# Value-projection pieces spread over the early steps, with retuned tensor-engine filler matmuls

A Trainium2 kernel in raw Bass, reviewed for correctness before it was run.

## The reference

~~~python
import numpy as np
import jax
import jax.numpy as jnp
def _softmax(x, axis=-1):
    return jax.nn.softmax(x, axis=axis)
def _gelu(x):
    return jax.nn.gelu(x, approximate=True)
def _silu(x):
    return jax.nn.silu(x)
def _sigmoid(x):
    return jax.nn.sigmoid(x)
def _layernorm(x, axis=-1, eps=1e-05):
    m = jnp.mean(x, axis=axis, keepdims=True)
    v = jnp.var(x, axis=axis, keepdims=True)
    return (x - m) / jnp.sqrt(v + eps)
def _scatter_add(tgt, idx, src, axis=0):
    return tgt.at[idx].add(src)
def _segment_sum(src, seg, n):
    return jax.ops.segment_sum(src, seg, n)
kernel_name = 'mk_xattn_ffn_d1_seqx_r8_addac0'
def setup_inputs(seed: int=0):
    np.random.seed(seed)
    _w = jnp.asarray
    def _rec_inputs():
        import jax
        import jax.numpy as jnp
        _rk = jax.random.key(seed)
        x = -0.0002928 + 1 * jax.random.normal(jax.random.fold_in(_rk, 1), (16, 256, 128), jnp.float32)
        _lenS = 256 - jax.random.randint(jax.random.fold_in(_rk, 7), (16,), 0, max(1, 256 // 4) + 1, jnp.int32)
        _lenS2 = 64 - jax.random.randint(jax.random.fold_in(_rk, 8), (16,), 0, max(1, 64 // 4) + 1, jnp.int32)
        _ctx_1024P = jax.random.normal(jax.random.fold_in(_rk, 11), (16, 16, 128), jnp.float32)
        _ctx_1024c = jax.random.dirichlet(jax.random.fold_in(_rk, 511), 0.3 * jnp.ones((16,), jnp.float32), (16, 64))
        _ctx_1024t = jnp.einsum('bsk,bkd->bsd', _ctx_1024c, _ctx_1024P)
        _ctx_1024t = _ctx_1024t * jax.lax.rsqrt(jnp.mean(jnp.square(_ctx_1024t)) + 1e-12) * 0.953939
        ctx_1024 = -1.39393e-06 + 0.999914 * (_ctx_1024t + 0.3 * jax.random.normal(jax.random.fold_in(_rk, 611), (16, 64, 128), jnp.float32))
        return (x, ctx_1024)
    x, ctx_1024 = _rec_inputs()
    def _L0_xattn_setup():
        import jax, jax.numpy as jnp
        import numpy as np
        EMBED_DIM = 128
        NUM_HEADS = 16
        HEAD_DIM = EMBED_DIM // NUM_HEADS
        B, NQ, K = (2, 256, 256)
        key = jax.random.key(seed)
        ks = jax.random.split(key, 11)
        s = 1.0 / np.sqrt(EMBED_DIM)
        return {'Q_input': jax.random.normal(ks[0], (B, NQ, EMBED_DIM), jnp.float32), 'K_input': jax.random.normal(ks[1], (B, K, EMBED_DIM), jnp.float32), 'V_input': jax.random.normal(ks[2], (B, K, EMBED_DIM), jnp.float32), 'Wq': jax.random.normal(ks[3], (EMBED_DIM, EMBED_DIM), jnp.float32) * s, 'bq': jnp.zeros((EMBED_DIM,), jnp.float32), 'Wk': jax.random.normal(ks[4], (EMBED_DIM, EMBED_DIM), jnp.float32) * s, 'bk': jnp.zeros((EMBED_DIM,), jnp.float32), 'Wv': jax.random.normal(ks[5], (EMBED_DIM, EMBED_DIM), jnp.float32) * s, 'bv': jnp.zeros((EMBED_DIM,), jnp.float32), 'Wo': jax.random.normal(ks[6], (EMBED_DIM, EMBED_DIM), jnp.float32) * s, 'bo': jnp.zeros((EMBED_DIM,), jnp.float32)}
    _L0_xattn_all = _L0_xattn_setup()
    _L0_xattn_in = {k: v for k, v in _L0_xattn_all.items() if k in ('Wq', 'bq', 'Wk', 'bk', 'Wv', 'bv', 'Wo', 'bo')}
    del _L0_xattn_all
    def _L0_ffn_setup():
        import jax, jax.numpy as jnp
        import numpy as np
        D_MODEL = 128
        D_FF = 512
        NUM_EXPERTS = 8
        B, N = (16, 128)
        key = jax.random.key(seed)
        ks = jax.random.split(key, 7)
        s_in = 1.0 / np.sqrt(D_MODEL)
        s_ff = 1.0 / np.sqrt(D_FF)
        return {'x': jax.random.normal(ks[0], (B, N, D_MODEL), dtype=jnp.float32), 'Wr': jax.random.uniform(ks[1], (D_MODEL, NUM_EXPERTS), jnp.float32, -s_in, s_in), 'br': jax.random.uniform(ks[2], (NUM_EXPERTS,), jnp.float32, -s_in, s_in), 'W1': jax.random.uniform(ks[3], (NUM_EXPERTS, D_MODEL, D_FF), jnp.float32, -s_in, s_in), 'b1': jax.random.uniform(ks[4], (NUM_EXPERTS, D_FF), jnp.float32, -s_in, s_in), 'W2': jax.random.uniform(ks[5], (NUM_EXPERTS, D_FF, D_MODEL), jnp.float32, -s_ff, s_ff), 'b2': jax.random.uniform(ks[6], (NUM_EXPERTS, D_MODEL), jnp.float32, -s_ff, s_ff)}
    _L0_ffn_all = _L0_ffn_setup()
    _L0_ffn_in = {k: v for k, v in _L0_ffn_all.items() if k in ('Wr', 'br', 'W1', 'b1', 'W2', 'b2')}
    del _L0_ffn_all
    return {'x': x, 'ctx_1024': ctx_1024, 'L0_xattn_Wq': _L0_xattn_in['Wq'], 'L0_xattn_bq': _L0_xattn_in['bq'], 'L0_xattn_Wk': _L0_xattn_in['Wk'], 'L0_xattn_bk': _L0_xattn_in['bk'], 'L0_xattn_Wv': _L0_xattn_in['Wv'], 'L0_xattn_bv': _L0_xattn_in['bv'], 'L0_xattn_Wo': _L0_xattn_in['Wo'], 'L0_xattn_bo': _L0_xattn_in['bo'], 'L0_ffn_Wr': _L0_ffn_in['Wr'], 'L0_ffn_br': _L0_ffn_in['br'], 'L0_ffn_W1': _L0_ffn_in['W1'], 'L0_ffn_b1': _L0_ffn_in['b1'], 'L0_ffn_W2': _L0_ffn_in['W2'], 'L0_ffn_b2': _L0_ffn_in['b2']}
def reference(x, ctx_1024, L0_xattn_Wq, L0_xattn_bq, L0_xattn_Wk, L0_xattn_bk, L0_xattn_Wv, L0_xattn_bv, L0_xattn_Wo, L0_xattn_bo, L0_ffn_Wr, L0_ffn_br, L0_ffn_W1, L0_ffn_b1, L0_ffn_W2, L0_ffn_b2):
    import jax
    import jax.numpy as jnp
    def _L0_xattn_ref(Q_input, K_input, V_input, Wq, bq, Wk, bk, Wv, bv, Wo, bo):
        import jax, jax.numpy as jnp
        import numpy as np
        EMBED_DIM = 128
        NUM_HEADS = 16
        HEAD_DIM = EMBED_DIM // NUM_HEADS
        B, NQ, K = (2, 256, 256)
        b, n_q, _ = Q_input.shape
        k = K_input.shape[1]
        Q = Q_input @ Wq.T + bq
        Kp = K_input @ Wk.T + bk
        V = V_input @ Wv.T + bv
        Q = Q.reshape(b, n_q, NUM_HEADS, HEAD_DIM).transpose(0, 2, 1, 3)
        Kp = Kp.reshape(b, k, NUM_HEADS, HEAD_DIM).transpose(0, 2, 1, 3)
        V = V.reshape(b, k, NUM_HEADS, HEAD_DIM).transpose(0, 2, 1, 3)
        scores = jnp.einsum('bhqd,bhkd->bhqk', Q, Kp) / jnp.sqrt(jnp.float32(HEAD_DIM))
        weights = jax.nn.softmax(scores, axis=-1)
        attn = jnp.einsum('bhqk,bhkd->bhqd', weights, V)
        attn = attn.transpose(0, 2, 1, 3).reshape(b, n_q, EMBED_DIM)
        return attn @ Wo.T + bo
    def _L0_ffn_ref(x, Wr, br, W1, b1, W2, b2):
        import jax, jax.numpy as jnp
        import numpy as np
        D_MODEL = 128
        D_FF = 512
        NUM_EXPERTS = 8
        B, N = (16, 128)
        scores = jnp.einsum('bh,he->be', x.mean(axis=1), Wr) + br
        top1 = jnp.argmax(scores, axis=-1)
        w1 = W1[top1]
        c1 = b1[top1]
        w2 = W2[top1]
        c2 = b2[top1]
        h = jax.nn.relu(jnp.einsum('bnh,bhf->bnf', x, w1) + c1[:, None, :])
        out = jnp.einsum('bnf,bfh->bnh', h, w2) + c2[:, None, :]
        return out
    x = x + _L0_xattn_ref(_layernorm(x, axis=-1), ctx_1024, ctx_1024, L0_xattn_Wq, L0_xattn_bq, L0_xattn_Wk, L0_xattn_bk, L0_xattn_Wv, L0_xattn_bv, L0_xattn_Wo, L0_xattn_bo)
    x = x + _L0_ffn_ref(_layernorm(x, axis=-1), L0_ffn_Wr, L0_ffn_br, L0_ffn_W1, L0_ffn_b1, L0_ffn_W2, L0_ffn_b2)
    return x
_drawn_inputs = setup_inputs
def setup_inputs(seed=0):
    import zlib
    import numpy as np
    out = dict(_drawn_inputs(seed))
    spreads = {'L0_xattn_bq': (0.0, 0.1),
     'L0_xattn_bk': (0.0, 0.8),
     'L0_xattn_bv': (0.0, 0.1),
     'L0_xattn_bo': (0.0, 0.1)}
    factors = {'L0_ffn_b1': 3.152}
    for name, (base, spread) in spreads.items():
        noise = np.random.default_rng([zlib.crc32(name.encode()), seed]).standard_normal(out[name].shape)
        drawn = base * np.exp(spread * noise) if base else spread * noise
        out[name] = jnp.asarray(drawn.astype(out[name].dtype))
    for name, factor in factors.items():
        out[name] = (out[name] * factor).astype(out[name].dtype)
    return out
~~~

## The kernel before

This version passed the check below.

Parts that the change does not touch are left out, as marked.

~~~python
import numpy as np
import concourse.bass as bass
from concourse import mybir
from contextlib import ExitStack
F32 = mybir.dt.float32
F32R = mybir.dt.float32r
U32 = mybir.dt.uint32
ALU = mybir.AluOpType
ACT = mybir.ActivationFunctionType
AX_X = mybir.AxisListType.X
P = 128
HEADS = 16
SLOTS = 4
EPS = 1e-5
_WIDTHS = [("ident", P), ("wq_t", P), ("wk_t", P), ("wr", 8), ("bq_col", 1), ("bk_col", 1), ("head_mask", SLOTS),
           ("half_mask", 2), ("max_rows", 2), ("v_fill", 32), ("wv_t", P), ("wo_t", P),
           ("bv_rep", P), ("bo_row", P), ("br_row", 8)]
COL = {}
_at = 0
for _name, _w in _WIDTHS:
    COL[_name] = (_at, _at + _w)
    _at += _w
CONST_W = _at
FIRST_W = COL["wv_t"][0]
def xattn_moe_kernel(nc, x, ctx_t, consts, experts, out):
    B, TOK, D = x.shape
    KEYS = ctx_t.shape[2]
    QT = TOK // P
    HD = D // HEADS
    FC = 4
    F = FC * P
    NE = experts.shape[0]
    HALF = P // 2
    GROUPS = 4
    PAIRS = HEADS // 2
    SCALE = 1.0 / float(np.sqrt(np.float32(HD)))
    assert D == P and QT == 2 and 2 * KEYS == P and HD == 8 and SLOTS == 4 and B == 16
    with ExitStack() as ctx:
        def sb(name, shape, dt=F32):
            return ctx.enter_context(nc.sbuf_tensor(name, shape, dt))
        def psum(name):
            return ctx.enter_context(nc.psum_tensor(name, [P, 2, TOK], F32))
        def sem(name):
            return ctx.enter_context(nc.semaphore(name))
        QB = 3
# ... lines 46 to 67 left out
        k_parts = sb("k_parts", [P, 2, B * KEYS], F32R)
        k_stack = sb("k_stack", [P, SLOTS, B * KEYS])
        k_all = sb("k_all", [P, SLOTS, B * KEYS], F32R)
        k_diag = sb("k_diag", [P, SLOTS, B, 2, KEYS], F32R)
        v_all = sb("v_all", [P, B, PAIRS, 2 * HD, 2])
        negmax = sb("negmax", [P, 2, QT, HEADS])
        negmax_t = sb("negmax_t", [HEADS, 2, TOK], F32R)
        probs_t = sb("probs_t", [P, PAIRS, TOK])
        heads_sb = sb("heads_sb", [P, 2, TOK])
        numer = sb("numer", [P, 2, TOK])
        denom = sb("denom", [P, 2, TOK])
        inv_sum = sb("inv_sum", [P, TOK])
        attn_t = sb("attn_t", [P, TOK])
        bo_all = sb("bo_all", [P, D])
        x_bo = sb("x_bo", [P, 2, QT, D])
        x1 = sb("x1", [P, 3, QT, D])
        x1_b2 = sb("x1_b2", [P, QT, D])
        xn2 = sb("xn2", [P, 2, QT, D])
        xn2_t = sb("xn2_t", [P, 2, TOK])
        tok_sum = sb("tok_sum", [P, 2])
        route = sb("route", [1, NE])
        route_top = sb("route_top", [1, 8])
        expert_id = sb("expert_id", [1, 2, 8], U32)
        EW = F + FC + F + D
        ew = sb("ew", [P, 2, EW])
        hid_t = sb("hid_t", [P, FC, TOK])
        y_sb = sb("y_sb", [P, 2, QT, D])
        bank_a, bank_b, bank_c, bank_d, bank_e, bank_f, bank_g, bank_q = [psum(f"bank_{k}") for k in "abcdefgq"]
        MAX_BANK = [bank_a, bank_b, bank_c, bank_d]
        SCORE_BANK = [bank_e, bank_f, bank_a, bank_b]
        UP_BANK = [bank_c, bank_d]
        def const(name):
            a, b = COL[name]
            return cst[:, a:b]
        def const_col(name, k):
            a = COL[name][0] + k
            return cst[:, a:a + 1]
        def b1_of(par, c):
            return ew[:, par, F + c:F + c + 1]
        def w2_of(par, c):
            return ew[:, par, F + FC + c * D:F + FC + (c + 1) * D]
        def b2_of(par):
            return ew[:, par, F + FC + F:EW]
        def flat(bank):
            return bank.rearrange("p a t -> p (a t)")
        XLOADS = [0, 1, 2, 4, 10, B]
        PIECE = 4
        CLOADS = [0, 4, 8, B]
        STATS_AT = {-3: (0,), -2: (1,), 0: (2, 3), 1: (4, 5), 2: (6, 7), **{t: (t + 5,) for t in range(3, B - 5)}}
        SCALE_AT = {-3: ((0, 1),), -2: ((1, 2),), 0: ((2, 3),), 1: ((3, 4),), 2: ((4, 6),), 3: ((6, 8),),
                    **{t: ((t + 4, t + 5),) for t in range(4, B - 4)}}
        XN_AT = {1: (3,), 2: (4,), 3: (5,), 4: (6, 7), **{t: (t + 3,) for t in range(5, B - 3)}}
        LATE = 1
        ENDING = 2
        VLATE = 4
        FILLERS = {0: 2, 1: 2, 2: 2, 3: 2, 4: 2}
        RAMP = 5
        def late(n):
            return n < LATE
        def ending(n):
            return n >= ENDING
        ON_DVE = 2
        x_in = [sem(f"x_in{k}") for k in range(len(XLOADS) - 1)]
        cst_in = [sem(f"cst_in{k}") for k in range(2)]
        ctx_in = [sem(f"ctx_in{k}") for k in range(len(CLOADS) - 1)]
        kstack_in = [sem(f"kstack_in{k}") for k in range(3)]
        qstack_in = [sem(f"qstack_in{k}") for k in range(QB)]
        max_in = [sem(f"max_in{k}") for k in range(QB)]
        up_in = [sem(f"up_in{k}") for k in range(2)]
        down_in = [sem(f"down_in{k}") for k in range(2)]
        y_out = [sem(f"y_out{k}") for k in range(2)]
        numer_in = sem("numer_in")
        denom_in = sem("denom_in")
        qzero_done = sem("qzero_done")
        qzero_pool = sem("qzero_pool")
        klo_done = sem("klo_done")
        kall_dve = sem("kall_dve")
        kzero_dve = sem("kzero_dve")
        xn1_dve = sem("xn1_dve")
        bo_done = sem("bo_done")
        st1_raw = sem("st1_raw")
        st1_done = sem("st1_done")
        max_done = sem("max_done")
        qlo_done = sem("qlo_done")
        inv_done = sem("inv_done")
        x1_done = sem("x1_done")
        st2_raw = sem("st2_raw")
        st2_done = sem("st2_done")
        route_done = sem("route_done")
        top_done = sem("top_done")
        id_done = sem("id_done")
        y_done = sem("y_done")
        khi_done = sem("khi_done")
        kall_act = sem("kall_act")
        v_act = sem("v_act")
        xn1_act = sem("xn1_act")
        xn1t_done = sem("xn1t_done")
        qhi_done = sem("qhi_done")
        maxt_done = sem("maxt_done")
        hid_done = sem("hid_done")
        exp_done = sem("exp_done")
        heads_out = sem("heads_out")
        xn2t_done = sem("xn2t_done")
        k_proj = sem("k_proj")
        v_proj = sem("v_proj")
        bv_proj = sem("bv_proj")
        tr1_done = sem("tr1_done")
        q_proj = sem("q_proj")
        smax_done = sem("smax_done")
        tmax_done = sem("tmax_done")
# ... lines 178 to 199 left out
        STEPS = range(-3, B + 6)
        def maxt_bank(n):
            return bank_d if n < RAMP else bank_f
        def live(n):
            return 0 <= n < B
        KGROUPS = [(0, PIECE), (PIECE, 2 * PIECE), (2 * PIECE, B)]
        def k_bank(g):
            return flat(bank_f) if g == 2 else bank_g[:, 1, :]
        def k_cols(g):
            return slice(KGROUPS[g][0] * KEYS, KGROUPS[g][1] * KEYS)
# ... lines 210 to 215 left out
        def _(sp):
# ... lines 217 to 223 left out
            def stack_k(g):
                cols = k_cols(g)
                if g == 0:
                    sp.wait_ge(kzero_dve, 1)
                else:
                    sp.wait_ge(kzero_pool, 1)
                sp.wait_ge(khi_done, g + 1)
# ... lines 231 to 259 left out
            def split_heads(n):
                sp.wait_ge(heads_out, n + 1)
                if n >= 2:
                    sp.wait_ge(inv_done, n - 1)
# ... lines 264 to 282 left out
            for t in STEPS:
                if live(t - 6):
                    store_y(t - 6)
                if live(t - 2):
                    split_heads(t - 2)
                if live(t + 1) and t < RAMP:
                    stack_q_high(t + 1)
                if live(t - 4) and not late(t - 4):
                    load_expert(t - 4)
                if live(t):
                    stack_max(t)
                if live(t + 1) and t >= RAMP:
                    stack_q_high(t + 1)
                if live(t + 1):
# ... lines 297 to 312 left out
        def _(pool):
# ... lines 314 to 362 left out
            def add_bo(n):
                if n == 0:
                    pool.wait_ge(bo_done, 1)
                if n >= 2:
                    pool.wait_ge(x1_done, n - 1)
                nc.gpsimd.tensor_tensor(x_bo[:, n % 2], x_sb[:, n],
                                        bo_all[:].unsqueeze(1).to_broadcast([P, QT, D]), ALU.add
# ... lines 370 to 378 left out
                pool.wait_ge(down_in[par], 16 * (n // 2 + 1))
                if n >= 1:
                    pool.wait_ge(y_done, n)
                nc.gpsimd.tensor_tensor(x1_b2[:], x1[:, n % 3], b2_of(par).unsqueeze(1).to_broadcast([P, QT, D]),
                                        ALU.add).then_inc(x1b2_done, 1)
            pool.wait_ge(half_set, 3)
            for t in STEPS:
                if t == 0:
                    pool.wait_ge(xn1_dve, 2 * QT)
                    zero_q()
                    fill_v(0)
                    diag_k(0, 0)
                    diag_k(0, 1)
                if t == 1:
                    fill_v(1)
                if t == 2:
                    fill_v(2)
                    fill_v(3)
                if live(t - 3):
                    normalise_heads(t - 3)
                if live(t - 5) and t > RAMP:
                    add_b2(t - 5)
                for a, b in SCALE_AT.get(t, ()):
                    scale1(a, b)
                if live(t - 2):
                    add_bo(t - 2)
                if live(t - 3):
                    norm2(t - 3)
                if live(t - 5) and t <= RAMP:
                    add_b2(t - 5)
                if t == 1:
                    diag_k(1, 0)
                    diag_k(1, 1)
                if t in (5, 6, 7, 8):
                    diag_k((t - 1) // 2, (t - 1) % 2)
        @block.scalar
        def _(act):
            act.dma_start(cst[:, 0:FIRST_W], consts[:, 0:FIRST_W]).then_inc(cst_in[0], 16)
            act.dma_start(cst[:, FIRST_W:], consts[:, FIRST_W:]).then_inc(cst_in[1], 16)
            for k in (1, 2):
                some = slice(CLOADS[k], CLOADS[k + 1])
                act.dma_start(ctx_sb[:, some], ctx_t[some].rearrange("b p k -> p b k")).then_inc(ctx_in[k], 16)
            act.wait_ge(half_set, 1)
            nc.scalar.activation(table_in[:], minus_half[:], ACT.Exp)
            def high_k(g):
                act.wait_ge(k_proj, g + 1)
                nc.scalar.activation(k_parts[:, 0, k_cols(g)], k_bank(g), ACT.Identity, bias=const("bk_col")
                                     ).then_inc(khi_done, 1)
            def place_k(c, slots):
                act.wait_ge(khi_done, min(c, 2) + 1)
                for m in slots:
                    nc.scalar.activation(k_all[:, m, cols_of(c)], k_parts[:, 0, cols_of(c)].bitcast(F32), ACT.Copy,
                                         scale=const_col("head_mask", m)).then_inc(kall_act, 1)
            def v_of(c):
                act.wait_ge(v_proj, max(c + 1, 4) if c >= 2 else c + 1)
                act.wait_ge(vfill_done, c + 1)
                for h in range(2):
                    rows = slice(HALF * h, HALF * (h + 1))
                    mine = v_all[rows, PIECE * c:PIECE * (c + 1)].rearrange("p b c r k -> p (b c) r k")
                    nc.scalar.copy(mine[:, :, HD * h:HD * (h + 1), 0],
                                   v_bank(c)[rows].rearrange("p (c d) -> p c d", d=HD)).then_inc(v_act, 1)
            def normalise_x(n):
                act.wait_ge(shift1_done, n + 1 - ON_DVE)
                for q in range(QT):
                    nc.scalar.activation(xn1[:, n, q, :], x_sb[:, n, q, :], ACT.Identity, bias=shift1[:, n, q, :],
                                         scale=rstd1[:, n, q, :]).then_inc(xn1_act, 1)
            def high_q(n):
                par = n % 2
                act.wait_ge(q_proj, n + 1)
                if n >= 2:
                    act.wait_ge(qstack_in[(n - 2) % QB], 48 * ((n - 2) // QB + 1))
                    act.wait_ge(smax_done, n - 1)
                nc.scalar.activation(q_parts[:, par, 0, :], bank_q[:, 1, :], ACT.Identity,
                                     bias=const("bq_col")).then_inc(qhi_done, 1)
            def exp_group(n, g):
                act.wait_ge(s_done, GROUPS * n + g + 1)
                if g == 0 and n >= 1:
                    act.wait_ge(pv_done, n)
                nc.scalar.activation(probs_t[:, 2 * g:2 * g + 2, :], SCORE_BANK[g][:], ACT.Exp,
                                     scale=SCALE).then_inc(exp_done, 1)
            def copy_heads(n):
                act.wait_ge(pv_done, n + 1)
                if n >= 1:
                    act.wait_ge(numer_in, 16 * n)
                    act.wait_ge(denom_in, 16 * n)
                nc.scalar.copy(heads_sb[:], bank_g[:]).then_inc(heads_out, 1)
            def xn2_transposed(n):
                par = n % 2
                act.wait_ge(tr2_done, n + 1)
                if n >= 2:
                    act.wait_ge(up_done, 2 * (n - 1))
                    act.wait_ge(logit_done, n - 1)
                nc.scalar.activation(xn2_t[:, par, :], bank_f[:, 0, :], ACT.Identity,
                                     accum_out=tok_sum[:, par:par + 1]).then_inc(xn2t_done, 1)
            def max_transposed(n):
                par = n % 2
                act.wait_ge(tmax_done, n + 1)
                if n >= 2:
                    act.wait_ge(max_in[(n - 2) % QB], 16 * ((n - 2) // QB + 1))
                nc.scalar.copy(negmax_t[:, par, :], maxt_bank(n)[0:HEADS, 0, :]).then_inc(maxt_done, 1)
            def xn1_transposed(n):
                act.wait_ge(tr1_done, n + 1)
                if n >= 1:
                    act.wait_ge(q_proj, n)
                nc.scalar.copy(xn1_t[:], bank_e[:, 0, :]).then_inc(xn1t_done, 1)
            def relu(n, half):
                par = n % 2
                if half == 0:
                    act.wait_ge(up_in[par], 16 * (n // 2 + 1))
                    if n >= 1:
                        act.wait_ge(down_done, n)
                for c in (2 * half, 2 * half + 1):
                    act.wait_ge(up_done, 2 * n + half + 1)
                    nc.scalar.activation(hid_t[:, c, :], UP_BANK[half][:, c % 2, :], ACT.Relu,
                                         bias=b1_of(par, c)).then_inc(hid_done, 1)
            for t in STEPS:
                if t == -2:
                    high_k(0)
                    place_k(0, (3,))
                if live(t - 4) and not late(t - 4) and not ending(t - 4):
                    xn2_transposed(t - 4)
                if live(t - 2):
                    copy_heads(t - 2)
                if live(t + 1) and t < RAMP:
                    xn1_transposed(t + 1)
                    high_q(t + 1)
                if t == 0:
                    high_k(1)
                if live(t - 4) and late(t - 4):
                    xn2_transposed(t - 4)
                if live(t - 1):
                    exp_group(t - 1, 0)
                    exp_group(t - 1, 1)
                if live(t) and t < RAMP:
                    max_transposed(t)
                if live(t - 1):
                    exp_group(t - 1, 2)
                    exp_group(t - 1, 3)
                if t == 0:
                    v_of(0)
                    normalise_x(2)
                    high_k(2)
                    place_k(1, range(SLOTS))
                if t == 1:
                    v_of(1)
                if t == VLATE:
                    v_of(2)
                    v_of(3)
                if live(t + 1) and t >= RAMP:
                    high_q(t + 1)
                if live(t) and t >= RAMP:
                    max_transposed(t)
                if live(t - 5):
                    relu(t - 5, 0)
                    relu(t - 5, 1)
                for n in XN_AT.get(t, ()):
                    normalise_x(n)
                if live(t + 2) and t >= RAMP - 1:
                    xn1_transposed(t + 2)
                if t in (5, 6):
                    place_k(2, (2 * t - 10, 2 * t - 9))
                if t in (7, 8):
                    place_k(3, (2 * t - 14, 2 * t - 13))
                if live(t - 3) and ending(t - 3):
                    xn2_transposed(t - 3)
        @block.tensor
        def _(pe):
            ident = const("ident")
            def keep_busy(bank, times):
                for _ in range(times):
                    nc.tensor.matmul(bank[:, 1, :], zeros[:, 0:P], zeros[:], start=True, stop=True)
            pe.wait_ge(zeros_set, 1)
            keep_busy(bank_f, 4)
            pe.wait_ge(cst_in[0], 16)
            def project_k(g):
                pe.wait_ge(ctx_in[g], 16)
                if g == 1:
                    pe.wait_ge(klo_done, 1)
                if g == 2:
                    pe.wait_ge(bo_done, 1)
                nc.tensor.matmul(k_bank(g), const("wk_t"), ctx_sb[:, KGROUPS[g][0]:KGROUPS[g][1]],
                                 start=True, stop=True).then_inc(k_proj, 1)
            def project_v(c):
                if c == 0:
                    pe.wait_ge(cst_in[1], 16)
                    pe.wait_ge(klo_done, 2)
                if c == 1:
                    pe.wait_ge(klo_done, 2)
                    pe.wait_ge(v_act, 2)
                if c == 2:
                    pe.wait_ge(heads_out, VLATE - 1)
                    pe.wait_ge(x1_done, VLATE - 2)
                for k in range(PIECE):
                    for h in range(2):
                        mm = nc.tensor.matmul(v_bank(c)[HALF * h:HALF * (h + 1), k * HALF:(k + 1) * HALF],
                                              ctx_sb[:, PIECE * c + k, :], const("wv_t")[:, HALF * h:HALF * (h + 1)],
                                              start=True, stop=True, tile_position=(0, HALF * h))
                mm.then_inc(v_proj, 1)
            def project_bv():
                pe.wait_ge(cst_in[1], 16)
                nc.tensor.matmul(bank_f[:, 0, 0:P], const("bv_rep"), const("wo_t"), start=True, stop=True
                                 ).then_inc(bv_proj, 1)
            def scores_for_max(n):
                par = n % 2
                pe.wait_ge(qhi_done, n + 1)
                pe.wait_ge(kall_dve, 1)
                pe.wait_ge(kall_act, 4 * (n // PIECE) + 1)
                if n >= 1:
                    pe.wait_ge(max_done, 4 * n)
                if 1 <= n <= RAMP:
                    pe.wait_ge(maxt_done, n)
                if n >= 2:
                    pe.wait_ge(exp_done, GROUPS * (n - 1))
                if n >= 6:
                    pe.wait_ge(hid_done, 4 * (n - 5))
                for q in range(QT):
                    for tile in range(4):
                        rows = slice(32 * tile, 32 * (tile + 1))
                        mm = nc.tensor.matmul(MAX_BANK[tile][:, q, :], q_parts[rows, par, 0, q * P:(q + 1) * P],
                                              k_all[rows, :, n * KEYS:(n + 1) * KEYS], start=True, stop=True,
                                              tile_position=(32 * tile, 0))
                mm.then_inc(smax_done, 1)
            def heads_product(n):
                if live(n - 4):
                    pe.wait_ge(y_done, n - 3)
                elif live(n - 2):
                    pe.wait_ge(x1_done, n - 1)
                if n >= 1:
                    pe.wait_ge(heads_out, n)
                if n == 0:
                    pe.wait_ge(v_act, 4)
                if n == VLATE - 1:
                    pe.wait_ge(v_act, 8)
                pe.wait_ge(exp_done, GROUPS * (n + 1))
                for c in range(PAIRS):
                    tile, a = c % 4, c // 4
                    mm = nc.tensor.matmul(bank_g[32 * tile:32 * (tile + 1), a, :],
                                          v_all[:, n, c].rearrange("p r k -> p (r k)"), probs_t[:, c, :],
                                          start=True, stop=True, tile_position=(0, 32 * tile))
                mm.then_inc(pv_done, 1)
            def logits(n):
                par = n % 2
                pe.wait_ge(xn2t_done, n + 1)
                if late(n) and n + 4 < RAMP:
                    pe.wait_ge(qlo_done, n + 6)
                elif live(n + 4):
                    pe.wait_ge(qlo_done, n + 5)
                if n >= 1:
                    pe.wait_ge(route_done, n)
                nc.tensor.matmul(bank_q[0:1, 0, 0:NE], tok_sum[:, par:par + 1], const("wr"),
                                 start=True, stop=True).then_inc(logit_done, 1)
            def scores_t(n):
                buf = n % QB
                pe.wait_ge(qstack_in[buf], 48 * (n // QB + 1))
                pe.wait_ge(max_in[buf], 16 * (n // QB + 1))
                if n < 3 * PIECE:
                    pe.wait_ge(kdiag_done, 2 * (n // PIECE + 1))
                else:
                    pe.wait_ge(kdiag_done, 8)
                if n == 0:
                    pe.wait_ge(klo_done, 3)
                pe.wait_ge(xn1t_done, min(n + 3, B))
                for shalf in range(2):
                    if shalf == 0 and n >= 3:
                        pe.wait_ge(xn2t_done, n - 2)
                    if shalf == 1 and live(n + 1):
                        pe.wait_ge(max_done, 4 * (n + 1) + 2)
                    for low in range(2):
                        for i in range(2):
                            rows = slice(HALF * i, HALF * (i + 1))
                            slot = 2 * shalf + low
                            mm = nc.tensor.matmul(SCORE_BANK[2 * shalf + i][:, low, :],
                                                  k_diag[rows, slot, n].rearrange("p h k -> p (h k)"),
                                                  q_stack[rows, buf, slot, :], start=True, stop=True)
                            if low == 1:
                                mm.then_inc(s_done, 1)
            def project_o(n):
                pe.wait_ge(attn_done, n + 1)
                if live(n + 1):
                    pe.wait_ge(heads_out, n + 2)
                elif live(n - 3):
                    pe.wait_ge(y_done, n - 2)
                for q in range(QT):
                    mm = nc.tensor.matmul(bank_g[:, 0, q * P:(q + 1) * P], attn_t[:, q * P:(q + 1) * P],
                                          const("wo_t"), start=True, stop=True)
                mm.then_inc(o_proj, 1)
            def project_q(n):
                pe.wait_ge(xn1t_done, n + 1)
                if n >= 1:
                    pe.wait_ge(qlo_done, n)
                if n <= RAMP:
                    if live(n - 6):
                        pe.wait_ge(route_done, n - 5)
# ... lines 672 to 675 left out
            def transpose_max(n):
                par = n % 2
                pe.wait_ge(max_done, 4 * (n + 1))
                if n >= RAMP:
                    pe.wait_ge(exp_done, GROUPS * (n - 1) + 2)
                for q in range(QT):
# ... lines 682 to 691 left out
                for c in (2 * half, 2 * half + 1):
                    mm = nc.tensor.matmul(UP_BANK[half][:, c % 2, :], ew[:, par, c * P:(c + 1) * P],
                                          xn2_t[:, par, :], start=True, stop=True)
                mm.then_inc(up_done, 1)
            def transpose1(n):
                if n < ON_DVE:
                    pe.wait_ge(xn1_dve, QT * (n + 1))
                else:
                    pe.wait_ge(xn1_act, QT * (n + 1 - ON_DVE))
                if live(n - 3):
                    pe.wait_ge(exp_done, GROUPS * (n - 3) + 1)
                if n >= 1:
                    pe.wait_ge(xn1t_done, n)
                for q in range(QT):
                    mm = nc.tensor.transpose(bank_e[:, 0, q * P:(q + 1) * P], xn1[:, n, q, :], ident)
                mm.then_inc(tr1_done, 1)
            def down(n, half):
                par = n % 2
                if half == 0:
                    pe.wait_ge(down_in[par], 16 * (n // 2 + 1))
                    if live(n + 2):
                        pe.wait_ge(x1_done, n + 3)
                    elif n >= 1:
                        pe.wait_ge(y_done, n)
                pe.wait_ge(hid_done, 4 * n + 2 * half + 2)
                for c in (2 * half, 2 * half + 1):
                    for q in range(QT):
                        mm = nc.tensor.matmul(bank_g[:, 0, q * P:(q + 1) * P], hid_t[:, c, q * P:(q + 1) * P],
                                              w2_of(par, c), start=(c == 0 and q == 0), stop=(c == FC - 1),
                                              skip_group_check=True)
                if half == 1:
                    mm.then_inc(down_done, 1)
            def transpose2(n):
                par = n % 2
                pe.wait_ge(xn2_done, QT * (n + 1))
                if live(n + 3) and n + 3 >= RAMP:
                    pe.wait_ge(maxt_done, n + 4)
                elif live(n + 2):
                    pe.wait_ge(exp_done, GROUPS * (n + 2) + 2)
                else:
                    pe.wait_ge(xn2t_done, n)
                for q in range(QT):
                    mm = nc.tensor.transpose(bank_f[:, 0, q * P:(q + 1) * P], xn2[:, par, q, :], ident)
                mm.then_inc(tr2_done, 1)
            for t in STEPS:
                if t == -2:
                    project_k(0)
                    keep_busy(bank_f, 2)
                if live(t):
                    scores_for_max(t)
                if live(t - 4) and not late(t - 4) and not ending(t - 4):
                    transpose2(t - 4)
                if live(t - 2):
                    heads_product(t - 2)
                if live(t + 1) and t < RAMP:
                    transpose1(t + 1)
                    project_q(t + 1)
                if t == -1:
                    project_bv()
                if t == 0:
                    project_k(1)
                if t == 3:
                    project_o(0)
                if live(t - 4) and late(t - 4):
                    transpose2(t - 4)
                if live(t - 4) and not late(t - 4):
                    logits(t - 4)
                if live(t - 1):
                    scores_t(t - 1)
                if live(t) and t < RAMP:
                    transpose_max(t)
                if t == 0:
                    project_v(0)
                    project_k(2)
                if t == 1:
                    project_v(1)
                if live(t - 3) and t > 3:
                    project_o(t - 3)
                if t == VLATE:
                    project_v(2)
                    project_v(3)
                if t in FILLERS:
                    keep_busy(bank_c, FILLERS[t])
                if live(t - 4) and late(t - 4):
                    logits(t - 4)
                if live(t + 1) and t >= RAMP:
                    project_q(t + 1)
                if live(t) and t >= RAMP:
                    transpose_max(t)
                if live(t - 5):
                    up(t - 5, 0)
                    up(t - 5, 1)
                if live(t + 2) and t >= RAMP - 1:
                    transpose1(t + 2)
                if live(t - 5):
                    down(t - 5, 0)
                    down(t - 5, 1)
                if live(t - 3) and ending(t - 3):
                    transpose2(t - 3)
        @block.vector
        def _(dve):
            nc.vector.memset(k_stack[:, :, 0:4 * KEYS], 0.0).then_inc(kzero_dve, 1)
            nc.vector.memset(q_stack[:, 0].bitcast(F32), 0.0).then_inc(qzero_done, 1)
            def low_k(g):
                dve.wait_ge(khi_done, g + 1)
                nc.vector.scalar_tensor_tensor(
                    out=k_parts[:, 1, k_cols(g)], in0=k_bank(g), scalar=const("bk_col"),
                    in1=k_parts[:, 0, k_cols(g)].bitcast(F32), op0=ALU.add, op1=ALU.subtract).then_inc(klo_done, 1)
            def place_k():
                dve.wait_ge(khi_done, 1)
                for m in range(3):
                    st = nc.vector.tensor_scalar(k_all[:, m, cols_of(0)], k_parts[:, 0, cols_of(0)].bitcast(F32),
                                                 const_col("head_mask", m), None, ALU.mult)
                st.then_inc(kall_dve, 1)
            def add_bias_rows():
                dve.wait_ge(bv_proj, 1)
                nc.vector.tensor_tensor(bo_all[:], bank_f[:, 0, 0:P], const("bo_row"), ALU.add).then_inc(bo_done, 1)
            def normalise_x(n):
                dve.wait_ge(rstd1_done, n + 1)
                for q in range(QT):
                    nc.vector.tensor_scalar(xn1[:, n, q, :], x_sb[:, n, q, :], mv1[:, n, q, 0:1],
                                            rstd1[:, n, q, :], ALU.subtract, ALU.mult).then_inc(xn1_dve, 1)
            def add_y(n):
                par = n % 2
                dve.wait_ge(down_done, n + 1)
                dve.wait_ge(x1b2_done, n + 1)
                if n >= 2:
                    dve.wait_ge(y_out[par], 16 * (n // 2))
                nc.vector.tensor_tensor(y_sb[:, par], bank_g[:, 0, :].rearrange("p (q d) -> p q d", q=QT),
                                        x1_b2[:], ALU.add).then_inc(y_done, 1)
            def reduce_max(n, tiles):
                par = n % 2
                if tiles[0] == 0:
                    dve.wait_ge(smax_done, n + 1)
                    if n >= 2:
                        dve.wait_ge(tmax_done, n - 1)
                for tile in tiles:
                    nc.vector.tensor_reduce(negmax[:, par, :, SLOTS * tile:SLOTS * (tile + 1)],
                                            MAX_BANK[tile][:].rearrange("p q (s k) -> p q s k", k=KEYS),
                                            AX_X, ALU.max, negate=True).then_inc(max_done, 1)
            def route_logits(n):
                dve.wait_ge(logit_done, n + 1)
# ... lines 834 to 838 left out
            def route_best(n):
                dve.wait_ge(route_done, n + 1)
                nc.vector.max(route_top[:], route[:]).then_inc(top_done, 1)
                dve.wait_ge(top_done, n + 1)
                if n >= 2:
                    dve.wait_ge(up_in[n % 2], 16 * (n // 2))
                nc.vector.max_index(expert_id[:, n % 2, :], route_top[:], route[:]).then_inc(id_done, 1)
            def add_x1(n):
# ... lines 847 to 851 left out
                nc.vector.tensor_tensor(x1[:, n % 3], bank_g[:, 0, :].rearrange("p (q d) -> p q d", q=QT),
                                        x_bo[:, par], ALU.add).then_inc(x1_done, 1)
            def stats2_of(n):
                par = n % 2
                dve.wait_ge(x1_done, n + 1)
                for q in range(QT):
                    st = nc.vector.bn_stats(stats2[:, par, q, :], x1[:, n % 3, q, :])
# ... lines 859 to 891 left out
            for t in STEPS:
# ... lines 893 to 909 left out
                if live(t - 4) and not late(t - 4):
                    route_best(t - 4)
                if live(t + 1) and 0 <= t < RAMP:
                    low_q(t + 1)
                if t == 0:
# ... lines 915 to 919 left out
                if live(t - 4) and late(t - 4):
                    route_logits(t - 4)
                    route_best(t - 4)
                if live(t + 1) and t >= RAMP:
                    low_q(t + 1)
                for n in STATS_AT.get(t, ()):
# ... lines 926 to 932 left out
_ARGS = ["x", "ctx_t", "consts", "experts"]
def kernel(**inputs):
# ... lines 935 to 938 left out
    B, TOK, D = x.shape
    KEYS = ctx.shape[1]
    W1, W2 = a["L0_ffn_W1"], a["L0_ffn_W2"]
    NE, _, F = W1.shape
    HD = D // HEADS
# ... lines 944 to 978 left out
    for name in _ARGS:
        v = np.ascontiguousarray(arrays[name])
        in_map[f"in_{name}"] = v
        args.append(nc.dram_tensor(f"in_{name}", v.shape, mybir.dt.from_np(v.dtype), kind="ExternalInput").ap())
    args.append(nc.dram_tensor("out_y", x.shape, F32, kind="ExternalOutput").ap())
# ... lines 984 to 987 left out
~~~

## The change

The change spreads the four value projections over steps 0 to 3. Pieces 2 and 3 no longer run together at step 4, so no single early step carries two of them. The semaphore counts of `project_v`, `v_of` and `heads_product` are adapted to the new order. Zero-operand filler matmuls are also redistributed, some of them into `bank_e`, to keep the tensor engine busy while it would otherwise wait during the ramp.

~~~diff
--- before.py
+++ after.py
@@ -118,10 +118,10 @@
                     **{t: ((t + 4, t + 5),) for t in range(4, B - 4)}}
         XN_AT = {1: (3,), 2: (4,), 3: (5,), 4: (6, 7), **{t: (t + 3,) for t in range(5, B - 3)}}
         LATE = 1
         ENDING = 2
-        VLATE = 4
-        FILLERS = {0: 2, 1: 2, 2: 2, 3: 2, 4: 2}
+        V_AT = {1: 1, 2: 2, 3: 3}
+        FILLERS = {1: 2, 2: 1, 3: 1, 4: 2}
         RAMP = 5
         def late(n):
             return n < LATE
         def ending(n):
@@ -429,9 +429,9 @@
                 for m in slots:
                     nc.scalar.activation(k_all[:, m, cols_of(c)], k_parts[:, 0, cols_of(c)].bitcast(F32), ACT.Copy,
                                          scale=const_col("head_mask", m)).then_inc(kall_act, 1)
             def v_of(c):
-                act.wait_ge(v_proj, max(c + 1, 4) if c >= 2 else c + 1)
+                act.wait_ge(v_proj, c + 1)
                 act.wait_ge(vfill_done, c + 1)
                 for h in range(2):
                     rows = slice(HALF * h, HALF * (h + 1))
                     mine = v_all[rows, PIECE * c:PIECE * (c + 1)].rearrange("p b c r k -> p (b c) r k")
@@ -518,13 +518,10 @@
                     v_of(0)
                     normalise_x(2)
                     high_k(2)
                     place_k(1, range(SLOTS))
-                if t == 1:
-                    v_of(1)
-                if t == VLATE:
-                    v_of(2)
-                    v_of(3)
+                if t in V_AT:
+                    v_of(V_AT[t])
                 if live(t + 1) and t >= RAMP:
                     high_q(t + 1)
                 if live(t) and t >= RAMP:
                     max_transposed(t)
@@ -564,11 +561,10 @@
                     pe.wait_ge(klo_done, 2)
                 if c == 1:
                     pe.wait_ge(klo_done, 2)
                     pe.wait_ge(v_act, 2)
-                if c == 2:
-                    pe.wait_ge(heads_out, VLATE - 1)
-                    pe.wait_ge(x1_done, VLATE - 2)
+                if c >= 2:
+                    pe.wait_ge(heads_out, c - 1)
                 for k in range(PIECE):
                     for h in range(2):
                         mm = nc.tensor.matmul(v_bank(c)[HALF * h:HALF * (h + 1), k * HALF:(k + 1) * HALF],
                                               ctx_sb[:, PIECE * c + k, :], const("wv_t")[:, HALF * h:HALF * (h + 1)],
@@ -606,10 +602,10 @@
                 if n >= 1:
                     pe.wait_ge(heads_out, n)
                 if n == 0:
                     pe.wait_ge(v_act, 4)
-                if n == VLATE - 1:
-                    pe.wait_ge(v_act, 8)
+                if n in (1, 2):
+                    pe.wait_ge(v_act, 4 + 2 * n)
                 pe.wait_ge(exp_done, GROUPS * (n + 1))
                 for c in range(PAIRS):
                     tile, a = c % 4, c // 4
                     mm = nc.tensor.matmul(bank_g[32 * tile:32 * (tile + 1), a, :],
@@ -742,10 +738,14 @@
                 if live(t - 4) and not late(t - 4) and not ending(t - 4):
                     transpose2(t - 4)
                 if live(t - 2):
                     heads_product(t - 2)
+                if t == 0:
+                    keep_busy(bank_e, 1)
                 if live(t + 1) and t < RAMP:
                     transpose1(t + 1)
+                    if 1 <= t < RAMP - 1:
+                        keep_busy(bank_e, 1)
                     project_q(t + 1)
                 if t == -1:
                     project_bv()
                 if t == 0:
@@ -757,20 +757,19 @@
                 if live(t - 4) and not late(t - 4):
                     logits(t - 4)
                 if live(t - 1):
                     scores_t(t - 1)
+                if t == 0:
+                    keep_busy(bank_e, 2)
                 if live(t) and t < RAMP:
                     transpose_max(t)
                 if t == 0:
                     project_v(0)
                     project_k(2)
-                if t == 1:
-                    project_v(1)
+                if t in V_AT:
+                    project_v(V_AT[t])
                 if live(t - 3) and t > 3:
                     project_o(t - 3)
-                if t == VLATE:
-                    project_v(2)
-                    project_v(3)
                 if t in FILLERS:
                     keep_busy(bank_c, FILLERS[t])
                 if live(t - 4) and late(t - 4):
                     logits(t - 4)
~~~

## The check

The check is the build for the chip, then a run in the instruction-level simulator with its race detector on. The run must end, and the outputs must be finite and agree with the reference within bounds. The ways it can end:

A. it passes
B. a data race: two accesses to the same memory (SBUF, PSUM or DRAM) that nothing orders, a PSUM bank conflict among them
C. a semaphore race: a wait that different increments can meet, or an increment or clear that is not ordered with a wait and can change what the wait sees
D. deadlock or hang: instructions wait on each other for ever, whether the build finds the cycle, the simulator stops, or the run times out
E. NaN or inf turns up in an output or on the way
F. wrong values: finite, but they differ from the reference by more than the check allows
G. a read of memory that was never written or still holds another tile's data, or an access out of bounds
H. the build refuses the kernel: no space, an operand or instruction that the hardware rules do not allow, or a check of the builder such as low-precision accumulation
I. the chip stops the program with an error

## The review, before the run

`v_bank` is not shown. The waits around it place all four pieces in `bank_g`. `project_v(0)` waits for `klo_done` 2, the last read of `k_bank(1)` = `bank_g[:, 1, :]`, and `heads_product`, which writes `bank_g`, waits on `v_act`. The old code wrote pieces 2 and 3 with no wait between them, so they sit in different halves.

**Fillers in bank_e (highest risk).**
- `keep_busy` writes `bank[:, 1, :]`. In steps 1, 2 and 3 the tensor order is `transpose1(t + 1)`, `keep_busy(bank_e, 1)`, `project_q(t + 1)`.
- `transpose1` writes `bank_e[:, 0, :]` and increments `tr1_done`. That releases `nc.scalar.copy(xn1_t[:], bank_e[:, 0, :])` on ScalarE.
- The filler carries no wait. The wait on `xn1t_done` comes only afterwards, inside `project_q`.
- At t = 1, `tr1_done` reaches 3, ScalarE may read `bank_e`, and TensorE writes the other half of `bank_e`. Nothing orders the two.
- One `[P, 2, 256]` fp32 tensor is exactly one 2 KiB bank, and both accesses cover all four quadrants. The Trainium skill's PSUM page says a TensorE write and a ScalarE read in one bank and quadrant collide even when the bytes are disjoint.
- The existing code respects this rule. `logits` waits on `qlo_done` although it writes `bank_q[0:1, 0, 0:NE]` and `low_q` concerns `bank_q[:, 1, :]`. The old `v_of(2)` waited for `v_proj` 4 although its own data needed only 3.
- The t = 0 fillers are safe. The first follows `project_q(0)`, which waited for `xn1t_done` 1. The pair follows `project_q(1)`, which waited for 2.

**project_v(3) against add_x1(0).**
- At t = 3 the tensor order is `project_o(0)`, `scores_t(2)`, `transpose_max(3)`, `project_v(3)`.
- `project_o(0)` writes `bank_g[:, 0, :]`, and VectorE reads it in `add_x1(0)`.
- The new guard is only `pe.wait_ge(heads_out, c - 1)`, that is 2. The old `x1_done` wait is gone, and x1_done ≥ 1 is what this place would need.
- `transpose_max(3)` proves only that `max_done` reached 16. At t = 4, `project_o(1)` follows `transpose_max(4)`, so `add_x1(1)` must come after every `reduce_max(4)` on VectorE, or the old kernel would have hung. With the same order at t = 3, nothing orders `add_x1(0)` before `project_v(3)`.
- The hidden VectorE lines could treat step 3 specially, so this is slightly less certain than the filler.

**Checked and found safe.**
- `v_act` counts: two increments per piece. `heads_product(0)` waits for 4, `heads_product(1)` for 6 and `heads_product(2)` for 8. These match `v_of(1)`, `v_of(2)` and `v_of(3)` at steps 1, 2 and 3.
- `v_proj` counts: one per piece in order, so `c + 1` is right. `project_v(3)` cannot overtake `v_of(2)`, because `heads_product(1)` stands between them and waits for 6.
- `project_v(2)` at t = 2: heads_out ≥ 1 covers `copy_heads(0)`, and no `project_o` has run yet.
- Deadlock: `copy_heads(t - 2)` precedes `v_of` on ScalarE, `heads_product(t - 2)` precedes `project_v` on TensorE, and GpSimd fills pieces 2 and 3 at t = 2. No cycle appears.
- `bank_c` fillers: each comes after `transpose_max(t)`, which waits for all four reductions. The transposed maxima are in `bank_d` in these steps.
- `transpose1(3)` and `transpose1(4)` wait for the earlier `exp_group(…, 0)` read of `bank_e`, so the fillers are clear of that read.
- Values: the fillers touch half 1 only, and `scores_t` rewrites it with `start=True`. Clearing the written bits leaves the transposed data in half 0 alone. Layouts, dtypes and SBUF allocations are unchanged.

The place that deserves the least trust is `keep_busy(bank_e, 1)` between `transpose1(t + 1)` and `project_q(t + 1)`. The dropped `x1_done` wait comes next. A pass would need a detector that ignores same-bank accesses to disjoint bytes.

A 15%, B 78%, C 1%, D 2%, E 0.5%, F 2%, G 0.5%, H 0.5%, I 0.5%.

Forecast: B

## The result

The version failed with a data race.

~~~text
PsumBankConflict: PSUM bank conflict (core 0): Activation READ(bank_e) and the earlier PE WRITE(bank_e) both use PSUM bank 4, partitions 0-31, and nothing orders them: the earlier instruction is PE instruction #48 and engine Activation is only synchronized with PE instructions through #47. Two engines may not access one 2048-byte PSUM bank within the same 32-partition quadrant at the same time, reads included and whether or not their bytes overlap (here partitions 0-127 on PE and 0-127 on Activation): the bank is one single-ported RAM per partition and the hardware does not arbitrate. On trn2 the NEFF runs to completion and NRT reports TRAINIUM_NC_ERROR_TYPE_PSUM_COLLISION (NRT_EXEC_COMPLETED_WITH_ERR, code 1004), a colliding read can return corrupted data and a colliding Activation or DVE write is mostly dropped; measured for every pairing of a PE write, an Activation read or write and a DVE read or write in one block, clean across quadrants and across banks. Order the two with a semaphore wait, or put them on different banks. (neuron-cc's scheduler fences such pairs, in a pass concourse does not run; Tile serializes the accesses to each PSUM bank.)
Prior Instruction I-1820 :  PE Matmult out=[dt.float32@bank_e_set+256:[[512, 128], [1, 256]]] in=[dt.float32@zeros_set:[[256, 128], [1, 256]], dt.float32@zeros_set:[[256, 128], [1, 128]]] start_tensor_calc=True stop_tensor_calc=True tile_size=(128, 128) tile_position=(0, 0) 
Current Instruction I-1117 : ACT TensorCopy wait:S[q_proj]>=2 out=[dt.float32@xn1_t_set:[[256, 128], [1, 256]]] in=[dt.float32@bank_e_set:[[512, 128], [1, 256]]]  update:S[xn1t_done]++1
~~~

## The repair

A later version passed the same check. Against the failing version:

~~~diff
--- before.py
+++ after.py
@@ -558,18 +558,20 @@
             def project_v(c):
                 if c == 0:
                     pe.wait_ge(cst_in[1], 16)
                     pe.wait_ge(klo_done, 2)
                 if c == 1:
                     pe.wait_ge(klo_done, 2)
                     pe.wait_ge(v_act, 2)
                 if c >= 2:
                     pe.wait_ge(heads_out, c - 1)
+                if c == 3:
+                    pe.wait_ge(x1_done, 1)
                 for k in range(PIECE):
                     for h in range(2):
                         mm = nc.tensor.matmul(v_bank(c)[HALF * h:HALF * (h + 1), k * HALF:(k + 1) * HALF],
                                               ctx_sb[:, PIECE * c + k, :], const("wv_t")[:, HALF * h:HALF * (h + 1)],
                                               start=True, stop=True, tile_position=(0, HALF * h))
                 mm.then_inc(v_proj, 1)
             def project_bv():
                 pe.wait_ge(cst_in[1], 16)
                 nc.tensor.matmul(bank_f[:, 0, 0:P], const("bv_rep"), const("wo_t"), start=True, stop=True
@@ -737,20 +739,20 @@
                     scores_for_max(t)
                 if live(t - 4) and not late(t - 4) and not ending(t - 4):
                     transpose2(t - 4)
                 if live(t - 2):
                     heads_product(t - 2)
                 if t == 0:
                     keep_busy(bank_e, 1)
                 if live(t + 1) and t < RAMP:
                     transpose1(t + 1)
-                    if 1 <= t < RAMP - 1:
-                        keep_busy(bank_e, 1)
+                    if 2 <= t < RAMP - 1:
+                        keep_busy(bank_f, 1)
                     project_q(t + 1)
                 if t == -1:
                     project_bv()
                 if t == 0:
                     project_k(1)
                 if t == 3:
                     project_o(0)
                 if live(t - 4) and late(t - 4):
                     transpose2(t - 4)
~~~

## Which parts matter

Each of these was run through the same check:

- only the part of the repair at lines 567 to 567 (from `for k in range(PIECE):`) of the failing version: failed with a data race, as before
- only the part of the repair at lines 746 to 747 (from `if 1 <= t < RAMP - 1:`) of the failing version: failed with a data race ("PsumBankConflict: PSUM bank conflict (core 0): DVE READ(bank_g) and the earlier PE WRITE(bank_g) both use PSUM bank 6, partitions 0-31, and nothing orders them: the earlier instruction is PE instruction #146 and engine DVE is only synchronized with PE instructions through #129. Two engines may not access one 2048-byte PSUM bank within the same 32-partition quadrant at the same time, reads included and whether or not their bytes overlap (here partitions 0-63 on PE and 0-127 on DVE): the bank is one single-ported RAM per partition and the hardware does not")

## Why

**First conflict.** In steps 1 to 3 TensorE runs `transpose1(t + 1)`, then `keep_busy(bank_e, 1)`, then `project_q(t + 1)`. The transposes fill `bank_e[:, 0, :]` and increment `tr1_done`. That releases ScalarE's `nc.scalar.copy(xn1_t[:], bank_e[:, 0, :])`. The filler carries no wait and writes `bank[:, 1, :]` of the same bank. The wait on `xn1t_done` comes only afterwards, inside `project_q`.

The message fits this place. Its ScalarE copy waits for `S[q_proj]>=2`. `xn1_transposed(n)` waits for `q_proj` n, so n = 2 and t = 1.

Counting TensorE instructions without waits gives the same answer, if the hidden `project_q` is one matmul and the hidden part of `transpose_max` two transposes:

- 7 through step -2
- 11 through step -1
- 37 through step 0
- 45 after `scores_for_max(1)`
- 47 after `transpose1(2)`

The filler is then #48. ScalarE knows TensorE only through #47, the increment of `tr1_done`. The bytes are disjoint: the write starts at element 256 and the read covers 0 to 255. A `[P, 2, TOK]` fp32 tensor is 2 × 256 × 4 = 2048 bytes, which is one bank.

**Second conflict, hidden behind the first.** At t = 3 `project_o(0)` writes `bank_g`, `add_x1(0)` reads it on VectorE, and `project_v(3)` writes `bank_g` again. The change replaced the waits on `heads_out` and `x1_done` by `pe.wait_ge(heads_out, c - 1)` alone. `heads_out` 2 says nothing about the VectorE read.

The partial run that changes only the filler reports exactly this: a VectorE read of `bank_g` against #146, with VectorE synchronized through #129. By the same count, in that version `project_o(0)` ends at #129, `scores_t(2)` at #137 and `transpose_max(3)` at #139. `project_v(3)` is then #140 to #147. #146 is its k = 3, h = 0 matmul, which writes partitions 0-63, as the message says.

**The repair.** Both parts are needed.

- `pe.wait_ge(x1_done, 1)` for c == 3 puts `add_x1(0)` before `project_v(3)`. Alone it left the failure as before.
- `if 2 <= t < RAMP - 1:` with `keep_busy(bank_f, 1)` takes the filler off the bank that ScalarE is reading, and drops it at t = 1. Alone it exposed the `bank_g` conflict.

These are cures. The first adds the missing order, and the second removes the shared bank.

The lower bound of 2 has a reason in the code. `k_bank(2)` is `flat(bank_f)`, written by `project_k(2)` at t = 0 and still to be read by `high_k(2)` and `low_k(2)`. TensorE first waits for `klo_done` 3 in `scores_t(0)`, which comes after the filler's place at t = 1. At t = 2 that wait lies behind it. `transpose2(0)` writes `bank_f` only at t = 4. A `bank_f` filler at t = 1 was not run.

**Lines the repair leaves alone.** `V_AT` (which puts `project_v(3)` behind `project_o(0)` at t = 3, and so makes the second wait necessary), the new `v_proj` and `v_act` thresholds, `FILLERS` and the `bank_e` fillers at t = 0 stand unchanged in the version that passed.

**Not settled.** The first run stops at one conflict. Whether the fillers at t = 2 and t = 3 would be reported on their own was not run. Whether the values would have come out wrong was not run either.

## On a chip

It would also do harm on a chip wherever the two accesses overlap in time: by the Trainium skill's PSUM page, a TensorE write and another engine's read in one bank and quadrant raise `PSUM_COLLISION`, the run ends with status 1004, and the colliding read can return wrong data, here in `xn1_t` or in `add_x1`'s input. The filler is issued directly behind the transposes that release the copy, so an overlap is possible, but no chip run is shown.

## The review in hindsight

The review forecast B and named the line that the tool reported. The deciding step was asking what stands between the transposes and the filler: "The filler carries no wait. The wait on `xn1t_done` comes only afterwards, inside `project_q`." It then applied the bank rule instead of comparing bytes, and used `logits`' wait on `qlo_done` as evidence that the existing code already fences halves of one bank. It also gave the trip, t = 1, which matches `S[q_proj]>=2`.

Its second suspicion held as well. It wrote that x1_done ≥ 1 "is what this place would need", and the repair adds exactly that wait. It reached this although `add_x1`'s place on VectorE and `v_bank` are in omitted lines, by reasoning from the order in which the old kernel could run without hanging. It stated the remaining uncertainty.

Its finding that the two groups of t = 0 fillers are safe is borne out, since they remain in the passing version. No real flaw shows.

## What to carry to other kernels

A matmul added only to keep TensorE busy is still a PSUM write: list every engine that may be reading or writing its bank at that point, and count the whole 2 KiB bank per 32-partition quadrant, even when the halves are disjoint. Placing it between a producer and the next wait on the consumer leaves it unordered against that consumer. When work moves to an earlier step and a wait is dropped, ask which read of the shared bank that wait covered and what covers it now. After the first reported conflict is repaired, check again, because a second can stand behind it.
